# A change to a kernel

A Trainium2 kernel in raw Bass. Each change is traced through the code before it is run; then its result is given, and at the end why.

## The inputs

From the reference program:

~~~python
kernel_name = 'mk_xattn_ffn_d1_seqx_r8_70d7e3'
~~~

The reference program's inputs, by name, type and shape:

~~~text
x: float32 [128, 64, 128]
ctx_1024: float32 [128, 64, 128]
L0_xattn_W_diff: float32 [128, 128]
L0_xattn_b_diff: float32 [128]
L0_xattn_ln_g: float32 [128]
L0_xattn_ln_b: float32 [128]
L0_xattn_W1: float32 [512, 128]
L0_xattn_b1: float32 [512]
L0_xattn_W2: float32 [128, 512]
L0_xattn_b2: float32 [128]
L0_ffn_weight: float32 [128, 128]
L0_ffn_bias: float32 [128]
~~~

## The kernel

This version passes the check below. Parts that the changes do not touch are left out, as marked.

~~~python
from contextlib import ExitStack
import concourse.bass as bass
from concourse import mybir
F32 = mybir.dt.float32
F32R = mybir.dt.float32r
BF16 = mybir.dt.bfloat16
F16 = mybir.dt.float16
F8 = mybir.dt.float8e4
ALU = mybir.AluOpType
ACT = mybir.ActivationFunctionType
AX = mybir.AxisListType
P = 128
LN_EPS = 1e-5
PROB_EPS = 1e-8
TANH_GAIN, TANH_SHIFT = 0.499, 0.5
E4M3FN_MAX = 448.0
E4M3_SAFE = 128.0
class Chunk:
    def __init__(self, half, odd, lag, chunks):
        self.n = 2 * half + (odd - lag)
        self.pair = half + (odd - lag) // 2
        self.buf = (odd - lag) % 2
        self.live = not isinstance(half, int) or 0 <= self.n < chunks
def wait(eng, sem, count):
    if isinstance(count, int) and count <= 0:
        return
    eng.wait_ge(sem, count)
def is_chunk(k, n):
    return isinstance(k.n, int) and k.n == n
def run_steps(eng, chunks, last_lag, step):
    for n in range(chunks + last_lag):
        step(lambda lag, n=n: Chunk(n // 2, n % 2, lag, chunks))
def xattn_ffn_kernel(nc, x, ctx_in, W_diff, b_diff, ln_g, ln_b, W1, b1, W2, b2, Wf, bf, out):
    B, S, D = x.shape
    HID = W1.shape[0]
    HB = HID // P
    assert D == P and 2 * S == P
    T = B * S // P
    G = 4
    C = G * D
    NC = T // G
    EPW = 256
# ... lines 43 to 45 left out
    with ExitStack() as ctx:
        def sb(name, shape, dt=F32):
            return ctx.enter_context(nc.sbuf_tensor(name, shape, dt))
        def sem(name):
            return ctx.enter_context(nc.semaphore(name))
        bank = [ctx.enter_context(nc.psum_tensor(f"bank{i}", [P, 512], F32)) for i in range(8)]
        X = sb("X", [P, T * D])
        TQK = sb("TQK", [P, 2 * T * D])
        TQ = TQK[:, 0:T * D]
        TK = TQK[:, T * D:2 * T * D]
        F = sb("F", [P, T * D])
        PV = sb("PV", [P, T * (D + 1)])
        SUM = sb("SUM", [P, 2 * T])
        SUMQ, SUMK = SUM[:, 0:T], SUM[:, T:2 * T]
        NORM = sb("NORM", [P, 2 * T])
        RNORM = sb("RNORM", [P, 2 * T])
        GAINQ = sb("GAINQ", [P, T])
        GAINK = sb("GAINK", [P, T])
        HALFK = sb("HALFK", [P, T])
        SHIFT = sb("SHIFT", [P, T])
        NRATIO = sb("NRATIO", [P, T])
        LRATIO = sb("LRATIO", [P, T])
        VARF = NRATIO
        RSTDF = HALFK
        ident = sb("ident", [P, P])
        half_c = sb("half_c", [P, 1])
        pow_c = sb("pow_c", [P, 2 * G])
        eps_c = sb("eps_c", [P, 2 * G])
        WdT = sb("WdT", [P, D])
        W1h = sb("W1h", [P, HID], F32R)
        W1l = sb("W1l", [P, HID], F32R)
        b1c = sb("b1c", [P, HB])
        b1_raw = sb("b1_raw", [P, HB])
        W2T = sb("W2T", [P, HB * D])
        Wf_raw = sb("Wf_raw", [P, D])
        Wf8 = sb("Wf8", [P, D], F8)
        WfT = sb("WfT", [P, D], BF16)
        ident8 = sb("ident8", [P, P], F8)
        rows = sb("rows", [P, 5 * D])
        bd_r, b2_r, g_r, b_r, bf_r = (rows[:, i * D:(i + 1) * D] for i in range(5))
        sel = sb("sel", [P, P], F32R)
        bd_hl = sb("bd_hl", [P, D], F32R)
        row_mean = sb("row_mean", [P, 1])
        g_col = sb("g_col", [P, 1])
        b_col = sb("b_col", [P, 1])
        LN_c = sb("LN_c", [P, 4 * C])
        ctx_c = LN_c[:, 0:2 * C]
        q_c = sb("q_c", [P, 2 * C])
        vT_c = sb("vT_c", [P, 2 * C])
        diff_c, dT_c = q_c, vT_c
        lT_c = sb("lT_c", [P, 2 * C])
        E_c = sb("E_c", [P, 2 * C])
        hTh = sb("hTh", [P, 2 * C], F32R)
        hTl = sb("hTl", [P, 2 * C], F32R)
        xstat = sb("xstat", [P, 2 * G * 6])
        xmv = sb("xmv", [P, 2 * G * 2])
        xgap = sb("xgap", [P, 2 * G])
        xvar = sb("xvar", [P, 2 * G])
        xrstd = sb("xrstd", [P, 2 * G])
        nrden = sb("nrden", [P, 2 * G])
        sso = sb("sso", [P, 2 * G])
        ovar = sb("ovar", [P, 2 * G])
        orstd = sb("orstd", [P, 2 * G])
        hid_c = TQ[:, 0:2 * HB * C]
        h_c = q_c
        x1_c = vT_c
        xq_c = ctx_c[:, 0:C // 2].bitcast(F8)
        xqT_c = ctx_c[:, C:2 * C].bitcast(BF16)
        r16_c = LN_c[:, 2 * C:3 * C].bitcast(F16)
        Wd_raw = E_c[:, 0:D]
        W1_raw, W1u = LN_c[:, 2 * C:2 * C + HB * D], LN_c[:, 3 * C:3 * C + HID]
        W2_raw = lT_c[:, 0:HID]
        wq = [SUM[:, :], NORM[:, :], RNORM[:, :]]
        centre = E_c[:, D:2 * D]
        sel_raw = E_c[:, 2 * D:3 * D]
        VT_B, P_B = (bank[0], bank[7]), (bank[1], bank[2], bank[6])
        D_B, L_B, S_B, EP_B = bank[2], bank[3], (bank[4], bank[7]), ((bank[5], bank[6]), (bank[0], bank[1]))
        M1_B, M2_B, HT_B, XQ_B, FF_B = (bank[0], bank[1]), (bank[2], bank[3]), bank[4], bank[5], bank[6]
        def chunk(t, k, width=C):
            return t[:, bass.ds(k.n * width, width)] if not isinstance(k.n, int) else t[:, k.n * width:(k.n + 1) * width]
        def buf(t, k, width=C):
            return t[:, k.buf * width:(k.buf + 1) * width]
        def tile(t, k, i):
            return t[:, k.buf * C + i * D:k.buf * C + (i + 1) * D]
        def tanh_both(k):
            sides = TQK[:, :].rearrange("p (s c) -> p s c", s=2)
            at = k.n * C
            return sides[:, :, bass.ds(at, C)] if not isinstance(at, int) else sides[:, :, at:at + C]
        def ln_tile(side, k, i):
            at = (2 * k.buf + side) * C + i * D
            return LN_c[:, at:at + D]
        def tiles(ap):
            return ap.rearrange("p (t d) -> p t d", d=D)
        def per_tile(t, k, i=0, n=G):
            at = k.n * G + i
            return t[:, bass.ds(at, n)] if not isinstance(at, int) else t[:, at:at + n]
        def all_tile(t, k, i, width=D, stride=D):
            at = (k.n * G + i) * stride
            return t[:, bass.ds(at, width)] if not isinstance(at, int) else t[:, at:at + width]
        def over_tiles(row):
            return row.unsqueeze(1).broadcast_to([P, G, D])
        def over_features(col):
            return col.unsqueeze(2).broadcast_to([P, G, D])
        def pv_chunk(k):
            w = D + 1
            at = k.n * G * w
            ap = PV[:, bass.ds(at, G * w)] if not isinstance(at, int) else PV[:, at:at + G * w]
            return ap.rearrange("p (t w) -> p t w", w=w)[:, :, 0:D]
        wd_in, bd_in, rows_in, w_in, wf_in, consts = (
            sem("wd_in"), sem("bd_in"), sem("rows_in"), sem("w_in"), sem("wf_in"), sem("consts"))
        row_step, bd_ready, b1_ready = sem("row_step"), sem("bd_ready"), sem("b1_ready")
        br_in, sel_step, sel_ready, hl_step, bd_hl_ready = (
            sem("br_in"), sem("sel_step"), sem("sel_ready"), sem("hl_step"), sem("bd_hl_ready"))
        rows_ready, wd_ps, wd_sb, w_ps, w_sb = (
            sem("rows_ready"), sem("wd_ps"), sem("wd_sb"), sem("w_ps"), sem("w_sb"))
        b1_ps, w_done, wf_step, wf_q, wf_ps, wf_sb, fb_ready, e_zero = (
            sem("b1_ps"), sem("w_done"), sem("wf_step"), sem("wf_q"), sem("wf_ps"), sem("wf_sb"),
            sem("fb_ready"), sem("e_zero"))
        x_in = [sem(f"x_in{i}") for i in range(2)]
        ctx_sem = [sem(f"ctx_in{i}") for i in range(2)]
        x_bn, x_halves, x_terms = sem("x_bn"), sem("x_halves"), sem("x_terms")
        x_var, x_rstd, xb_ready = sem("x_var"), sem("x_rstd"), sem("xb_ready")
        q_ready, pb_ps, pq_ready = sem("q_ready"), sem("pb_ps"), sem("pq_ready")
        tanh_k, tanh_q = sem("tanh_k"), sem("tanh_q")
        vT_ps, vT_sb, P_ps, P_sb = sem("vT_ps"), sem("vT_sb"), sem("P_ps"), sem("P_sb")
        norm_step, halfk_ready, norms, lratio = sem("norm_step"), sem("halfk_ready"), sem("norms"), sem("lratio")
        kscaled = sem("kscaled")
        kpart, ln_ready, diff_ready, lr_ready = sem("kpart"), sem("ln_ready"), sem("diff_ready"), sem("lr_ready")
        dT_ps, dT_sb, lT_ps, lT_sb = sem("dT_ps"), sem("dT_sb"), sem("lT_ps"), sem("lT_sb")
        s_ps, e_ready, ep_ps, rden, f_ready = sem("s_ps"), sem("e_ready"), sem("ep_ps"), sem("rden"), sem("f_ready")
        fvar_ready, feps_ready = sem("fvar_ready"), sem("feps_ready")
        h_ready, hT_ps, hi_ready, lo_ready = sem("h_ready"), sem("hT_ps"), sem("hi_ready"), sem("lo_ready")
        m1_ps, gelu_ready, m2_ps, o_ready = sem("m1_ps"), sem("gelu_ready"), sem("m2_ps"), sem("o_ready")
        fln_ready, frstd, ovar_ready, oeps_ready, orstd_ready = (
            sem("fln_ready"), sem("frstd"), sem("ovar_ready"), sem("oeps_ready"), sem("orstd_ready"))
        xn_ready, x1_ready, x1_bn, x1_halves, x1_terms, x1_var, x1_rstd = (
            sem("xn_ready"), sem("x1_ready"), sem("x1_bn"), sem("x1_halves"), sem("x1_terms"), sem("x1_var"),
            sem("x1_rstd"))
        x1b_ready, xq_ready, xqT_ps, xqT_sb, ff_ps, r16_ready, y_ready = (
            sem("x1b_ready"), sem("xq_ready"), sem("xqT_ps"), sem("xqT_sb"), sem("ff_ps"), sem("r16_ready"),
            sem("y_ready"))
        stored = sem("stored")
        CONSTS = 8
        EARLY = NC - 2
        block = ctx.enter_context(nc.Block())
        @block.sync
        def _(sp):
            def load(k):
                wait(sp, tanh_k, k.n - 1)
                wait(sp, vT_ps, k.n - 1)
                sp.dma_start(tiles(buf(ctx_c, k)), ctx_d[k.n]).then_inc(ctx_sem[k.buf], 16)
                wait(sp, x_var, k.n - 1)
                sp.dma_start(tiles(chunk(X, k)), x_d[k.n]).then_inc(x_in[k.buf], 16)
            for n in range(2):
                load(Chunk(0, n, 0, NC))
            sp.dma_start(W1_raw.rearrange("p (j d) -> p j d", d=D),
                         W1.rearrange("(j p) d -> p j d", p=P)).then_inc(w_in, 16)
            sp.dma_start(W2_raw, W2).then_inc(w_in, 16)
            sp.dma_start(g_col[:, :], ln_g.unsqueeze(1), allow_slow_non_contiguous=True).then_inc(w_in, 16)
            sp.dma_start(b_col[:, :], ln_b.unsqueeze(1), allow_slow_non_contiguous=True).then_inc(w_in, 16)
            sp.dma_start(b1_raw[:, :], b1.rearrange("(j p) -> p j", p=P),
                         allow_slow_non_contiguous=True).then_inc(w_in, 16)
            for n in range(2, 4):
                load(Chunk(n // 2, n % 2, 0, NC))
            for row, vec in ((b2_r, b2), (g_r, ln_g), (bf_r, bf)):
                sp.dma_start(row, vec.unsqueeze(0).broadcast_to([P, D])).then_inc(rows_in, 16)
            sp.dma_start(Wf_raw[:, :], Wf).then_inc(wf_in, 16)
            for n in range(4, NC):
                load(Chunk(n // 2, n % 2, 0, NC))
            def store(k):
                wait(sp, y_ready, k.n + 1)
                sp.dma_start(out_d[k.n], tiles(chunk(F, k))).then_inc(stored, 16)
            for n in range(NC):
                store(Chunk(n // 2, n % 2, 0, NC))
            sp.wait_ge(stored, 16 * NC)
        @block.gpsimd
        def _(pool):
            pool.memset(ident[:, :], 0.0).then_inc(consts, 1)
            pool.wait_ge(consts, 1)
            pool.affine_select(out=ident[:, :], in_=ident[:, :], compare_op=ALU.not_equal, fill=1.0,
                               base=0, pattern=[[-1, P]], channel_multiplier=1).then_inc(consts, 1)
            pool.memset(pow_c[:, :], -0.5).then_inc(consts, 1)
            pool.wait_ge(consts, 3)
            pool.tensor_scalar(centre, ident[:, :], -1.0 / D, None, ALU.add).then_inc(consts, 1)
            pool.memset(eps_c[:, :], LN_EPS).then_inc(consts, 1)
            pool.tensor_copy(ident8[:, :], ident[:, :], saturate=False).then_inc(consts, 1)
            pool.memset(half_c[:, :], TANH_SHIFT).then_inc(consts, 1)
            pool.memset(PV[:, :].rearrange("p (t w) -> p t w", w=D + 1)[:, :, D:D + 1], -1.0).then_inc(consts, 1)
            def phase1(at):
# ... lines 235 to 240 left out
                if k.live:
                    pool.wait_ge(q_ready, k.n + 1)
                    if is_chunk(k, 0):
                        pool.wait_ge(br_in, 16)
                    pool.tensor_tensor(tiles(chunk(X, k)), tiles(chunk(X, k)), over_tiles(b_r),
                                       ALU.add).then_inc(xb_ready, 1)
                if is_chunk(k, 2):
                    pool.wait_ge(w_ps, 1)
                    pool.wait_ge(sel_ready, 1)
                    pool.memset(E_c[:, :], 0.0).then_inc(e_zero, 1)
            run_steps(pool, NC, 1, phase1)
            def phase2(at):
                k = at(0)
                if k.live:
                    wait(pool, dT_ps, k.n - 1)
                    if is_chunk(k, EARLY):
                        pool.wait_ge(norms, 2)
                    pool.tensor_tensor(tiles(buf(diff_c, k)), tiles(chunk(TK, k)),
                                       over_features(per_tile(GAINK, k)), ALU.mult).then_inc(kscaled, 1)
                    pool.wait_ge(kscaled, k.n + 1)
                    pool.tensor_tensor(tiles(buf(diff_c, k)), tiles(buf(diff_c, k)),
                                       over_features(per_tile(SHIFT, k)), ALU.add).then_inc(kpart, 1)
            pool.wait_ge(norms, 1)
            run_steps(pool, NC, 0, phase2)
            n = [0]
            def link(ins):
                n[0] += 1
                ins.then_inc(wf_step, 1)
                pool.wait_ge(wf_step, n[0])
            pool.wait_ge(wf_in, 16)
            link(pool.tensor_scalar(wq[0], Wf_raw[:, :], E4M3FN_MAX, -E4M3FN_MAX, ALU.min, ALU.max))
            link(pool.tensor_scalar(wq[1], wq[0], E4M3_SAFE, -E4M3_SAFE, ALU.min, ALU.max))
            link(pool.tensor_copy(Wf8[:, :], wq[1], saturate=False))
            link(pool.tensor_copy(wq[1], Wf8[:, :]))
            link(pool.tensor_scalar(wq[2], wq[0], 0.5, None, ALU.mult))
            link(pool.tensor_copy(Wf8[:, :], wq[2], saturate=False))
            link(pool.tensor_copy(wq[2], Wf8[:, :]))
            link(pool.tensor_scalar(wq[2], wq[2], 2.0, None, ALU.mult))
            link(pool.tensor_tensor(wq[0], wq[0], wq[0], ALU.mult))
            link(pool.tensor_scalar(wq[0], wq[0], E4M3_SAFE * E4M3_SAFE, None, ALU.is_gt))
            link(pool.tensor_tensor(wq[2], wq[2], wq[1], ALU.subtract))
            link(pool.tensor_tensor(wq[2], wq[2], wq[0], ALU.mult))
            pool.tensor_tensor(wq[1], wq[1], wq[2], ALU.add).then_inc(wf_q, 1)
            def phase3(at):
                k = at(4)
                if k.live:
                    pool.wait_ge(x1_ready, k.n + 1)
                    pool.tensor_tensor(tiles(chunk(F, k)), tiles(buf(x1_c, k)), over_tiles(bf_r),
                                       ALU.add).then_inc(x1b_ready, 1)
                k = at(2)
                if k.live:
                    pool.wait_ge(ovar_ready, k.n + 1)
                    wait(pool, xn_ready, k.n - 1)
                    pool.tensor_tensor(buf(ovar, k, G), buf(sso, k, G), eps_c[:, 0:G], ALU.add).then_inc(oeps_ready, 1)
                    pool.wait_ge(oeps_ready, k.n + 1)
                    pool.tensor_tensor(buf(orstd, k, G), buf(ovar, k, G), pow_c[:, 0:G], ALU.pow).then_inc(orstd_ready, 1)
                k = at(6)
                if k.live:
                    pool.wait_ge(r16_ready, k.n + 1)
                    pool.wait_ge(x1b_ready, k.n + 1)
                    pool.tensor_tensor(chunk(F, k), buf(r16_c, k), chunk(F, k), ALU.add).then_inc(y_ready, 1)
                k = at(0)
                if k.live:
                    pool.wait_ge(h_ready, k.n + 1)
                    pool.tensor_tensor(tiles(chunk(F, k)), tiles(chunk(F, k)), over_tiles(b2_r),
                                       ALU.add).then_inc(fb_ready, 1)
                k = at(3)
                if k.live:
                    pool.wait_ge(x1_var, k.n + 1)
                    wait(pool, xq_ready, k.n - 1)
                    pool.tensor_tensor(buf(xrstd, k, G), buf(xvar, k, G), pow_c[:, 0:G], ALU.pow).then_inc(x1_rstd, 1)
            late = slice(EARLY * G, NC * G)
            pool.wait_ge(fvar_ready, NC)
            pool.tensor_tensor(VARF[:, late], VARF[:, late], eps_c[:, :], ALU.add).then_inc(feps_ready, 1)
            pool.wait_ge(feps_ready, 1)
            pool.tensor_tensor(RSTDF[:, late], VARF[:, late], pow_c[:, :], ALU.pow).then_inc(frstd, 1)
            pool.wait_ge(rows_ready, 1)
            run_steps(pool, NC, 6, phase3)
        @block.scalar
        def _(act):
            act.dma_start(Wd_raw, W_diff).then_inc(wd_in, 16)
            act.dma_start(bd_r, b_diff.unsqueeze(0).broadcast_to([P, D])).then_inc(bd_in, 16)
            act.dma_start(b_r, ln_b.unsqueeze(0).broadcast_to([P, D])).then_inc(br_in, 16)
            act.wait_ge(wd_ps, 1)
            act.activation(WdT[:, :], bank[6][:, 0:D], ACT.Copy).then_inc(wd_sb, 1)
            def phase1(at):
                k = at(0)
                if k.live:
                    act.wait_ge(ctx_sem[k.buf], 16 * (k.pair + 1))
                    for i in range(G):
                        last = act.activation(all_tile(TK, k, i), tile(ctx_c, k, i), ACT.Tanh,
                                              accum_out=per_tile(SUMK, k, i, 1))
                    last.then_inc(tanh_k, 1)
                    act.wait_ge(vT_ps, k.n + 1)
                    wait(act, P_ps, k.n - 1)
                    act.activation(buf(vT_c, k), VT_B[k.buf][:, :], ACT.Copy).then_inc(vT_sb, 1)
                k = at(1)
                if k.live:
                    act.wait_ge(P_ps, k.n + 1)
                    if is_chunk(k, 0):
                        act.wait_ge(consts, CONSTS)
                    act.activation(pv_chunk(k), tiles(P_B[k.n % 3][:, :]), ACT.Copy).then_inc(P_sb, 1)
                k = at(2)
                if k.live:
                    act.wait_ge(q_ready, k.n + 1)
                    for i in range(G):
                        last = act.activation(all_tile(TQ, k, i), all_tile(F, k, i), ACT.Tanh,
                                              accum_out=per_tile(SUMQ, k, i, 1))
                    last.then_inc(tanh_q, 1)
                if is_chunk(k, 0):
# ... lines 351 to 354 left out
                    act.activation(W2T[:, :], bank[4][:, :], ACT.Copy).then_inc(w_sb, 1)
            run_steps(act, NC, 2, phase1)
            act.preload_act_table_set("natural_log_exp_and_others")
            def upper_half(h):
                act.wait_ge(hT_ps, h.n + 1)
                wait(act, m1_ps, HB * (h.n - 1))
                act.activation(buf(hTh, h), HT_B[:, :], ACT.Copy).then_inc(hi_ready, 1)
            def phase2(at):
# ... lines 363 to 372 left out
                if k.live:
                    act.wait_ge(s_ps, k.n + 1)
                    wait(act, ep_ps, k.n - 1)
                    for h in range(2):
                        rows_h = slice(h * S, (h + 1) * S)
                        last = act.activation(tiles(buf(E_c, k))[rows_h, :, rows_h],
                                              tiles(S_B[k.buf][:, :])[rows_h, :, rows_h],
                                              ACT.Exp, scale=-float(D) ** -0.5)
                    last.then_inc(e_ready, 1)
# ... lines 382 to 399 left out
                if is_chunk(k, EARLY - 1):
# ... lines 401 to 404 left out
                    act.activation(RSTDF[:, cols], VARF[:, cols], ACT.Exp, scale=-0.5).then_inc(frstd, 1)
            act.wait_ge(w_done, 1)
            act.wait_ge(b1_ready, 1)
            act.wait_ge(e_zero, 1)
            run_steps(act, NC, 3, phase2)
            def phase3(at):
                h, m, o, q = at(0), at(1), at(2), at(5)
                def gelu(j):
                    if m.live:
                        act.wait_ge(m1_ps, HB * m.n + (j + 1))
                        if j == 0:
                            wait(act, m2_ps, m.n - 1)
                        act.activation(buf(hid_c, m, HB * C)[:, j * C:(j + 1) * C], M1_B[j % 2][:, :], ACT.Gelu,
                                       bias=b1c[:, j:j + 1]).then_inc(gelu_ready, 1)
                gelu(0)
                gelu(1)
                if is_chunk(m, 0):
                    act.wait_ge(wf_ps, 1)
                    act.activation(WfT[:, :], bank[7][:, 0:D], ACT.Copy).then_inc(wf_sb, 1)
                if h.live and not is_chunk(h, 0):
                    upper_half(h)
                if o.live:
                    act.wait_ge(o_ready, o.n + 1)
                    wait(act, oeps_ready, o.n - 1)
                    for i in range(G):
                        last = act.activation(all_tile(TK, o, i), all_tile(F, o, i), ACT.Square,
                                              scale=float(D) ** -0.5,
                                              accum_out=sso[:, o.buf * G + i:o.buf * G + i + 1])
                    last.then_inc(ovar_ready, 1)
                gelu(2)
                gelu(3)
                if q.live:
                    act.wait_ge(xqT_ps, q.n + 1)
                    wait(act, ff_ps, q.n - 1)
                    act.activation(buf(xqT_c, q), XQ_B[:, :], ACT.Copy).then_inc(xqT_sb, 1)
                    act.wait_ge(ff_ps, q.n + 1)
                    wait(act, y_ready, q.n - 1)
                    act.activation(buf(r16_c, q), FF_B[:, :], ACT.Copy).then_inc(r16_ready, 1)
            run_steps(act, NC, 5, phase3)
        @block.vector
        def _(dve):
            def centre_row(row, steps_before):
                n = steps_before
                dve.tensor_reduce(row_mean[:, :], row, AX.X, ALU.add).then_inc(row_step, 1)
                dve.wait_ge(row_step, n + 1)
                dve.tensor_scalar(row_mean[:, :], row_mean[:, :], 1.0 / D, None, ALU.mult).then_inc(row_step, 1)
                dve.wait_ge(row_step, n + 2)
                return dve.tensor_scalar(row, row, row_mean[:, :], None, ALU.subtract)
            def split_row(row, hl, steps_before):
                n = steps_before
                dve.tensor_copy(hl, row).then_inc(hl_step, 1)
                dve.wait_ge(hl_step, n + 1)
                low = hl[S:P, :]
                return dve.tensor_tensor(low, row[S:P, :], low.bitcast(F32), ALU.subtract)
# ... lines 459 to 464 left out
            dve.wait_ge(bd_in, 16)
            centre_row(bd_r, 0).then_inc(bd_ready, 1)
            dve.wait_ge(bd_ready, 1)
            split_row(bd_r, bd_hl[:, :], 0).then_inc(bd_hl_ready, 1)
            def stats_terms(k, taken, halves):
                st = xstat[:, k.buf * G * 6:(k.buf + 1) * G * 6].rearrange("p (t s) -> p t s", s=6)
                mv = xmv[:, k.buf * G * 2:(k.buf + 1) * G * 2].rearrange("p (t s) -> p t s", s=2)
                gap = buf(xgap, k, G)
                dve.wait_ge(taken, k.n + 1)
                dve.tensor_tensor(mv, st[:, :, 1:3], st[:, :, 4:6], ALU.add)
                dve.tensor_tensor(gap, st[:, :, 1], st[:, :, 4], ALU.subtract).then_inc(halves, 1)
            def stats_halves(k, halves, terms):
                mv = xmv[:, k.buf * G * 2:(k.buf + 1) * G * 2].rearrange("p (t s) -> p t s", s=2)
                gap = buf(xgap, k, G)
                dve.wait_ge(halves, k.n + 1)
                dve.scalar_tensor_tensor(out=gap, in0=gap, scalar=0.25, in1=gap, op0=ALU.mult, op1=ALU.mult)
                dve.tensor_scalar(mv[:, :, 1], mv[:, :, 1], 1.0 / D, LN_EPS, ALU.mult, ALU.add)
                dve.tensor_scalar(mv[:, :, 0], mv[:, :, 0], 0.5, None, ALU.mult).then_inc(terms, 1)
            def stats_var(k, terms, done):
                mv = xmv[:, k.buf * G * 2:(k.buf + 1) * G * 2].rearrange("p (t s) -> p t s", s=2)
                dve.wait_ge(terms, k.n + 1)
                dve.tensor_tensor(buf(xvar, k, G), buf(xgap, k, G), mv[:, :, 1], ALU.add).then_inc(done, 1)
            def take_norms(first, end, part):
                cols, n = slice(first * G, end * G), 2 * part
# ... lines 489 to 491 left out
                dve.tensor_scalar(norm, sums, TANH_GAIN, TANH_SHIFT * D + PROB_EPS,
                                  ALU.mult, ALU.add).then_inc(norm_step, 1)
                dve.wait_ge(norm_step, n + 1)
                dve.reciprocal(rnorm, norm).then_inc(norm_step, 1)
# ... lines 496 to 504 left out
            def phase1(at):
                s, q, r = at(0), at(1), at(3)
                if s.live:
                    dve.wait_ge(x_in[s.buf], 16 * (s.pair + 1))
                    for i in range(G):
                        last = dve.bn_stats(xstat[:, (s.buf * G + i) * 6:(s.buf * G + i + 1) * 6], all_tile(X, s, i))
                    last.then_inc(x_bn, 1)
                if r.live:
                    dve.wait_ge(tanh_q, r.n + 1)
                    dve.wait_ge(pb_ps, r.n + 1)
                    dve.tensor_tensor(chunk(F, r), P_B[r.n % 3][:, :], chunk(F, r), ALU.add).then_inc(pq_ready, 1)
                if is_chunk(q, NC - 1):
                    dve.wait_ge(w_sb, 1)
                    dve.scalar_tensor_tensor(out=W1l[:, :], in0=bank[3][:, :], scalar=g_col[:, 0:1],
                                             in1=W1h[:, :].bitcast(F32), op0=ALU.mult,
                                             op1=ALU.subtract).then_inc(w_done, 1)
                if s.live:
                    wait(dve, q_ready, s.n - 1)
# ... lines 523 to 525 left out
                if q.live:
                    dve.wait_ge(x_rstd, q.n + 1)
                    for i in range(G):
                        m = (q.buf * G + i) * 2
                        last = dve.tensor_scalar(all_tile(F, q, i), all_tile(X, q, i), xmv[:, m:m + 1],
                                                 xrstd[:, q.buf * G + i:q.buf * G + i + 1], ALU.subtract, ALU.mult)
                    last.then_inc(q_ready, 1)
                if is_chunk(r, EARLY - 1):
                    take_norms(0, EARLY, 0)
                    dve.wait_ge(b1_ps, 1)
                    dve.tensor_tensor(b1c[:, :], bank[5][:, 0:HB], b1_raw[:, :], ALU.add).then_inc(b1_ready, 1)
            run_steps(dve, NC, 3, phase1)
            take_norms(EARLY, NC, 1)
            def take_h(h):
                wait(dve, hT_ps, h.n - 1)
                dve.tensor_tensor(tiles(buf(h_c, h)), tiles(chunk(F, h)), over_features(per_tile(RSTDF, h)),
                                  ALU.mult).then_inc(h_ready, 1)
            def phase2(at):
                k = at(0)
                if k.live:
                    dve.wait_ge(kpart, k.n + 1)
                    for i in range(G):
                        last = dve.scalar_tensor_tensor(out=tile(diff_c, k, i), in0=all_tile(TQ, k, i),
                                                        scalar=per_tile(GAINQ, k, i, 1),
                                                        in1=tile(diff_c, k, i), op0=ALU.mult, op1=ALU.add)
                    last.then_inc(diff_ready, 1)
                    dve.wait_ge(ln_ready, k.n + 1)
                    if is_chunk(k, 0):
                        dve.wait_ge(lratio, 1)
                    for i in range(G):
                        last = dve.scalar_tensor_tensor(out=ln_tile(1, k, i), in0=ln_tile(0, k, i),
                                                        scalar=per_tile(LRATIO, k, i, 1), in1=ln_tile(1, k, i),
                                                        op0=ALU.add, op1=ALU.subtract)
                    last.then_inc(lr_ready, 1)
                k = at(2)
                if k.live:
# ... lines 562 to 568 left out
                    for i in range(G):
                        ep = EP_B[k.buf][i // 2][:, (i % 2) * EPW:(i % 2) * EPW + D]
                        last = dve.scalar_tensor_tensor(out=all_tile(F, k, i), in0=ep,
                                                        scalar=nrden[:, k.buf * G + i:k.buf * G + i + 1],
                                                        in1=all_tile(F, k, i), op0=ALU.mult, op1=ALU.add)
                    last.then_inc(f_ready, 1)
                if is_chunk(k, NC - 2):
                    dve.wait_ge(frstd, 1)
                    take_h(Chunk(0, 0, 0, NC))
                    dve.wait_ge(rows_in, 16 * 3)
                    centre_row(b2_r, 2).then_inc(rows_ready, 1)
            dve.wait_ge(pq_ready, NC)
            run_steps(dve, NC, 2, phase2)
            def output(o):
                if o.live:
                    dve.wait_ge(m2_ps, o.n + 1)
                    dve.wait_ge(fb_ready, o.n + 1)
                    dve.tensor_tensor(chunk(F, o), M2_B[o.buf][:, :], chunk(F, o), ALU.add).then_inc(o_ready, 1)
            def residual(x1):
                if x1.live:
                    dve.wait_ge(orstd_ready, x1.n + 1)
                    for i in range(G):
                        last = dve.scalar_tensor_tensor(out=all_tile(F, x1, i), in0=all_tile(F, x1, i),
                                                        scalar=orstd[:, x1.buf * G + i:x1.buf * G + i + 1],
                                                        in1=g_r, op0=ALU.mult, op1=ALU.mult)
                    last.then_inc(xn_ready, 1)
                    dve.wait_ge(xn_ready, x1.n + 1)
                    wait(dve, x1b_ready, x1.n - 1)
                    wait(dve, xq_ready, x1.n - 1)
                    dve.tensor_tensor(buf(x1_c, x1), chunk(X, x1), chunk(F, x1), ALU.add).then_inc(x1_ready, 1)
            def phase3(at):
                h, mlp, o, x1, q = at(0), at(1), at(2), at(3), at(4)
                if is_chunk(h, 2):
                    dve.wait_ge(frstd, 2)
                if h.live and not is_chunk(h, 0):
                    take_h(h)
                if mlp.live:
                    output(o)
                    residual(x1)
                else:
                    residual(x1)
                    output(o)
                if q.live:
                    wait(dve, xqT_ps, q.n - 1)
                    dve.wait_ge(x1_rstd, q.n + 1)
                if x1.live:
                    dve.wait_ge(x1_ready, x1.n + 1)
                    for i in range(G):
                        at_i = x1.buf * G + i
                        last = dve.bn_stats(xstat[:, at_i * 6:at_i * 6 + 6], tile(x1_c, x1, i))
                    last.then_inc(x1_bn, 1)
                if q.live:
                    for i in range(G):
                        m = (q.buf * G + i) * 2
                        last = dve.tensor_scalar(tile(xq_c, q, i), tile(x1_c, q, i), xmv[:, m:m + 1],
                                                 xrstd[:, q.buf * G + i:q.buf * G + i + 1],
                                                 ALU.subtract, ALU.mult, saturate=False)
                    last.then_inc(xq_ready, 1)
                if x1.live:
                    wait(dve, x1_rstd, x1.n - 1)
                    stats_terms(x1, x1_bn, x1_halves)
                if h.live:
                    dve.wait_ge(hi_ready, h.n + 1)
                    dve.tensor_tensor(buf(hTl, h), HT_B[:, :], buf(hTh, h).bitcast(F32),
                                      ALU.subtract).then_inc(lo_ready, 1)
                if x1.live:
                    stats_halves(x1, x1_halves, x1_terms)
                    stats_var(x1, x1_terms, x1_var)
            dve.wait_ge(xb_ready, NC)
            run_steps(dve, NC, 4, phase3)
        @block.tensor
        def _(pe):
            pe.wait_ge(consts, CONSTS)
            pe.wait_ge(wd_in, 16)
            pe.matmul(bank[6][:, 0:D], Wd_raw, centre, start=True, stop=True).then_inc(wd_ps, 1)
            def phase1(at):
                k = at(0)
                if k.live:
                    pe.wait_ge(ctx_sem[k.buf], 16 * (k.pair + 1))
                    wait(pe, vT_sb, k.n - 1)
                    for i in range(G):
                        last = pe.transpose(VT_B[k.buf][:, i * D:(i + 1) * D], tile(ctx_c, k, i), ident[:, :])
                    last.then_inc(vT_ps, 1)
                k = at(1)
                if k.live:
# ... lines 654 to 657 left out
                    for i in range(G):
                        last = pe.matmul(P_B[k.n % 3][:, i * D:(i + 1) * D], tile(vT_c, k, i), WdT[:, :],
                                         start=(i == 0), stop=False, skip_group_check=True)
                    last.then_inc(P_ps, 1)
                k = at(2)
                if k.live:
                    if is_chunk(k, 0):
                        pe.wait_ge(bd_hl_ready, 1)
                        pe.wait_ge(sel_ready, 1)
                    pe.wait_ge(P_sb, k.n + 1)
                    pe.matmul(P_B[k.n % 3][:, :], sel[:, :], over_tiles(bd_hl[:, :]), start=False, stop=True,
                              skip_group_check=True).then_inc(pb_ps, 1)
                k = at(1)
                if is_chunk(k, 1):
# ... lines 672 to 676 left out
                    last.then_inc(w_ps, 1)
            run_steps(pe, NC, 2, phase1)
            pe.wait_ge(w_sb, 1)
            for j in range(HB):
                last = pe.matmul(bank[5][:, j:j + 1], W1u[:, j * D:(j + 1) * D], b_col[:, :], start=True, stop=True)
            last.then_inc(b1_ps, 1)
            def phase2(at):
                k = at(2)
                if k.live:
                    pe.wait_ge(e_ready, k.n + 1)
                    wait(pe, f_ready, k.n - 1)
                    for i in range(G):
                        o = (i % 2) * EPW
                        last = pe.matmul(EP_B[k.buf][i // 2][:, o:o + D + 1], tile(E_c, k, i),
                                         all_tile(PV, k, i, D + 1, D + 1), start=True, stop=True)
                    last.then_inc(ep_ps, 1)
                k = at(1)
                if k.live:
# ... lines 695 to 697 left out
                    for i in range(G):
                        last = pe.matmul(S_B[k.buf][:, i * D:(i + 1) * D], tile(lT_c, k, i), tile(dT_c, k, i),
                                         start=True, stop=True)
                    last.then_inc(s_ps, 1)
                k = at(0)
                if k.live:
                    pe.wait_ge(diff_ready, k.n + 1)
                    wait(pe, dT_sb, k.n)
                    for i in range(G):
                        last = pe.transpose(D_B[:, i * D:(i + 1) * D], tile(diff_c, k, i), ident[:, :])
                    last.then_inc(dT_ps, 1)
                    pe.wait_ge(lr_ready, k.n + 1)
# ... lines 710 to 713 left out
            pe.wait_ge(pq_ready, NC)
            pe.wait_ge(w_done, 1)
            run_steps(pe, NC, 2, phase2)
            def phase3(at):
                h, m, q = at(0), at(1), at(5)
                def mlp1(j):
# ... lines 720 to 731 left out
                def mlp2(j):
                    if m.live:
                        if j == 0:
                            wait(pe, o_ready, m.n - 1)
                        pe.wait_ge(gelu_ready, HB * m.n + (j + 1))
                        for i in range(G):
                            last = pe.matmul(M2_B[m.buf][:, i * D:(i + 1) * D],
                                             buf(hid_c, m, HB * C)[:, j * C + i * D:j * C + (i + 1) * D],
                                             W2T[:, j * D:(j + 1) * D], start=(j == 0 and i == 0), stop=(j == HB - 1),
                                             skip_group_check=True)
                        if j == HB - 1:
                            last.then_inc(m2_ps, 1)
                mlp1(0)
                mlp1(1)
                if is_chunk(m, 0):
                    pe.wait_ge(wf_q, 1)
                    pe.transpose(bank[7][:, 0:D], wq[1], ident[:, :]).then_inc(wf_ps, 1)
                if q.live:
                    pe.wait_ge(xq_ready, q.n + 1)
                    wait(pe, xqT_sb, q.n)
                if h.live:
                    pe.wait_ge(h_ready, h.n + 1)
                    wait(pe, lo_ready, h.n)
                    wait(pe, hi_ready, h.n)
# ... lines 756 to 758 left out
                if q.live:
                    for i in range(G):
                        last = pe.matmul(XQ_B[:, i * D:(i + 1) * D], tile(xq_c, q, i), ident8[:, :],
                                         start=True, stop=True)
                    last.then_inc(xqT_ps, 1)
                mlp2(0)
                mlp1(2)
# ... lines 766 to 769 left out
                if q.live:
                    if is_chunk(q, 0):
                        pe.wait_ge(wf_sb, 1)
                    pe.wait_ge(xqT_sb, q.n + 1)
                    wait(pe, r16_ready, q.n)
                    for i in range(G):
                        last = pe.matmul(FF_B[:, i * D:(i + 1) * D], tile(xqT_c, q, i), WfT[:, :],
                                         start=True, stop=True)
                    last.then_inc(ff_ps, 1)
            pe.wait_ge(e_ready, NC)
            run_steps(pe, NC, 5, phase3)
_INS = ['x', 'ctx_1024', 'L0_xattn_W_diff', 'L0_xattn_b_diff', 'L0_xattn_ln_g', 'L0_xattn_ln_b', 'L0_xattn_W1',
        'L0_xattn_b1', 'L0_xattn_W2', 'L0_xattn_b2', 'L0_ffn_weight', 'L0_ffn_bias']
def kernel(**inputs):
# ... lines 784 to 789 left out
    for name in _INS:
        a = _np.ascontiguousarray(inputs[name])
        arrays[f"in_{name}_dram"] = a
        args.append(nc.dram_tensor(f"in_{name}_dram", a.shape, _mybir.dt.from_np(a.dtype), kind="ExternalInput").ap())
    shape = arrays["in_x_dram"].shape
    args.append(nc.dram_tensor("out_0_dram", shape, _mybir.dt.float32, kind="ExternalOutput").ap())
# ... lines 796 to 799 left out
~~~

## The check

Each version is built for the chip and then run in the instruction-level simulator with its race detector on. The run must end, and the outputs must be finite and agree with the reference within bounds. A version can fail by a data race, a semaphore race, a deadlock, NaN or inf, wrong values, a read of memory that it has not written, or a refusal by the build. The simulator fills memory that was never written with NaN and refuses most reads of bytes that still belong to an earlier tile.

## Change 1, to the kernel above

~~~diff
--- before.py
+++ after.py
@@ -77,12 +77,12 @@
         b1c = sb("b1c", [P, HB])
         b1_raw = sb("b1_raw", [P, HB])
         W2T = sb("W2T", [P, HB * D])
-        Wf_raw = sb("Wf_raw", [P, D])
         Wf8 = sb("Wf8", [P, D], F8)
         WfT = sb("WfT", [P, D], BF16)
         ident8 = sb("ident8", [P, P], F8)
         rows = sb("rows", [P, 5 * D])
         bd_r, b2_r, g_r, b_r, bf_r = (rows[:, i * D:(i + 1) * D] for i in range(5))
+        Wf_raw = bd_r
         sel = sb("sel", [P, P], F32R)
         bd_hl = sb("bd_hl", [P, D], F32R)
         row_mean = sb("row_mean", [P, 1])
@@ -108,7 +108,6 @@
         orstd = sb("orstd", [P, 2 * G])
         hid_c = TQ[:, 0:2 * HB * C]
         h_c = q_c
-        x1_c = vT_c
         xq_c = ctx_c[:, 0:C // 2].bitcast(F8)
         xqT_c = ctx_c[:, C:2 * C].bitcast(BF16)
         r16_c = LN_c[:, 2 * C:3 * C].bitcast(F16)
@@ -158,9 +157,11 @@
             sem("br_in"), sem("sel_step"), sem("sel_ready"), sem("hl_step"), sem("bd_hl_ready"))
         rows_ready, wd_ps, wd_sb, w_ps, w_sb = (
             sem("rows_ready"), sem("wd_ps"), sem("wd_sb"), sem("w_ps"), sem("w_sb"))
-        b1_ps, w_done, wf_step, wf_q, wf_ps, wf_sb, fb_ready, e_zero = (
+        b1_ps, w_done, wf_step, wf_q, wf_ps, wf_sb, e_zero = (
             sem("b1_ps"), sem("w_done"), sem("wf_step"), sem("wf_q"), sem("wf_ps"), sem("wf_sb"),
-            sem("fb_ready"), sem("e_zero"))
+            sem("e_zero"))
+        b2_added = [sem(f"b2_added{i}") for i in range(2)]
+        bf_added = [sem(f"bf_added{i}") for i in range(2)]
         x_in = [sem(f"x_in{i}") for i in range(2)]
         ctx_sem = [sem(f"ctx_in{i}") for i in range(2)]
         x_bn, x_halves, x_terms = sem("x_bn"), sem("x_halves"), sem("x_terms")
@@ -181,9 +182,8 @@
         xn_ready, x1_ready, x1_bn, x1_halves, x1_terms, x1_var, x1_rstd = (
             sem("xn_ready"), sem("x1_ready"), sem("x1_bn"), sem("x1_halves"), sem("x1_terms"), sem("x1_var"),
             sem("x1_rstd"))
-        x1b_ready, xq_ready, xqT_ps, xqT_sb, ff_ps, r16_ready, y_ready = (
-            sem("x1b_ready"), sem("xq_ready"), sem("xqT_ps"), sem("xqT_sb"), sem("ff_ps"), sem("r16_ready"),
-            sem("y_ready"))
+        xq_ready, xqT_ps, xqT_sb, ff_ps, r16_ready, y_ready = (
+            sem("xq_ready"), sem("xqT_ps"), sem("xqT_sb"), sem("ff_ps"), sem("r16_ready"), sem("y_ready"))
         stored = sem("stored")
         CONSTS = 8
         EARLY = NC - 2
@@ -209,9 +209,10 @@
                 load(Chunk(n // 2, n % 2, 0, NC))
             for row, vec in ((b2_r, b2), (g_r, ln_g), (bf_r, bf)):
                 sp.dma_start(row, vec.unsqueeze(0).broadcast_to([P, D])).then_inc(rows_in, 16)
-            sp.dma_start(Wf_raw[:, :], Wf).then_inc(wf_in, 16)
             for n in range(4, NC):
                 load(Chunk(n // 2, n % 2, 0, NC))
+            sp.wait_ge(bd_hl_ready, 1)
+            sp.dma_start(Wf_raw, Wf).then_inc(wf_in, 16)
             def store(k):
                 wait(sp, y_ready, k.n + 1)
                 sp.dma_start(out_d[k.n], tiles(chunk(F, k))).then_inc(stored, 16)
@@ -268,7 +269,7 @@
                 ins.then_inc(wf_step, 1)
                 pool.wait_ge(wf_step, n[0])
             pool.wait_ge(wf_in, 16)
-            link(pool.tensor_scalar(wq[0], Wf_raw[:, :], E4M3FN_MAX, -E4M3FN_MAX, ALU.min, ALU.max))
+            link(pool.tensor_scalar(wq[0], Wf_raw, E4M3FN_MAX, -E4M3FN_MAX, ALU.min, ALU.max))
             link(pool.tensor_scalar(wq[1], wq[0], E4M3_SAFE, -E4M3_SAFE, ALU.min, ALU.max))
             link(pool.tensor_copy(Wf8[:, :], wq[1], saturate=False))
             link(pool.tensor_copy(wq[1], Wf8[:, :]))
@@ -282,11 +283,10 @@
             link(pool.tensor_tensor(wq[2], wq[2], wq[0], ALU.mult))
             pool.tensor_tensor(wq[1], wq[1], wq[2], ALU.add).then_inc(wf_q, 1)
             def phase3(at):
-                k = at(4)
-                if k.live:
-                    pool.wait_ge(x1_ready, k.n + 1)
-                    pool.tensor_tensor(tiles(chunk(F, k)), tiles(buf(x1_c, k)), over_tiles(bf_r),
-                                       ALU.add).then_inc(x1b_ready, 1)
+                k = at(0)
+                if k.live:
+                    pool.wait_ge(h_ready, k.n + 1)
+                    pool.dma_start(tiles(chunk(F, k)), over_tiles(b2_r), accum_op=ALU.add).then_inc(b2_added[k.buf], 16)
                 k = at(2)
                 if k.live:
                     pool.wait_ge(ovar_ready, k.n + 1)
@@ -294,16 +294,10 @@
                     pool.tensor_tensor(buf(ovar, k, G), buf(sso, k, G), eps_c[:, 0:G], ALU.add).then_inc(oeps_ready, 1)
                     pool.wait_ge(oeps_ready, k.n + 1)
                     pool.tensor_tensor(buf(orstd, k, G), buf(ovar, k, G), pow_c[:, 0:G], ALU.pow).then_inc(orstd_ready, 1)
-                k = at(6)
-                if k.live:
-                    pool.wait_ge(r16_ready, k.n + 1)
-                    pool.wait_ge(x1b_ready, k.n + 1)
-                    pool.tensor_tensor(chunk(F, k), buf(r16_c, k), chunk(F, k), ALU.add).then_inc(y_ready, 1)
-                k = at(0)
-                if k.live:
-                    pool.wait_ge(h_ready, k.n + 1)
-                    pool.tensor_tensor(tiles(chunk(F, k)), tiles(chunk(F, k)), over_tiles(b2_r),
-                                       ALU.add).then_inc(fb_ready, 1)
+                k = at(4)
+                if k.live:
+                    pool.wait_ge(xq_ready, k.n + 1)
+                    pool.dma_start(tiles(chunk(F, k)), over_tiles(bf_r), accum_op=ALU.add).then_inc(bf_added[k.buf], 16)
                 k = at(3)
                 if k.live:
                     pool.wait_ge(x1_var, k.n + 1)
@@ -315,7 +309,7 @@
             pool.wait_ge(feps_ready, 1)
             pool.tensor_tensor(RSTDF[:, late], VARF[:, late], pow_c[:, :], ALU.pow).then_inc(frstd, 1)
             pool.wait_ge(rows_ready, 1)
-            run_steps(pool, NC, 6, phase3)
+            run_steps(pool, NC, 4, phase3)
         @block.scalar
         def _(act):
             act.dma_start(Wd_raw, W_diff).then_inc(wd_in, 16)
@@ -582,7 +576,7 @@
             def output(o):
                 if o.live:
                     dve.wait_ge(m2_ps, o.n + 1)
-                    dve.wait_ge(fb_ready, o.n + 1)
+                    dve.wait_ge(b2_added[o.buf], 16 * (o.pair + 1))
                     dve.tensor_tensor(chunk(F, o), M2_B[o.buf][:, :], chunk(F, o), ALU.add).then_inc(o_ready, 1)
             def residual(x1):
                 if x1.live:
@@ -593,11 +587,14 @@
                                                         in1=g_r, op0=ALU.mult, op1=ALU.mult)
                     last.then_inc(xn_ready, 1)
                     dve.wait_ge(xn_ready, x1.n + 1)
-                    wait(dve, x1b_ready, x1.n - 1)
-                    wait(dve, xq_ready, x1.n - 1)
-                    dve.tensor_tensor(buf(x1_c, x1), chunk(X, x1), chunk(F, x1), ALU.add).then_inc(x1_ready, 1)
+                    dve.tensor_tensor(chunk(F, x1), chunk(X, x1), chunk(F, x1), ALU.add).then_inc(x1_ready, 1)
+            def result(y):
+                if y.live:
+                    dve.wait_ge(r16_ready, y.n + 1)
+                    dve.wait_ge(bf_added[y.buf], 16 * (y.pair + 1))
+                    dve.tensor_tensor(chunk(F, y), buf(r16_c, y), chunk(F, y), ALU.add).then_inc(y_ready, 1)
             def phase3(at):
-                h, mlp, o, x1, q = at(0), at(1), at(2), at(3), at(4)
+                h, mlp, o, x1, q, y = at(0), at(1), at(2), at(3), at(4), at(6)
                 if is_chunk(h, 2):
                     dve.wait_ge(frstd, 2)
                 if h.live and not is_chunk(h, 0):
@@ -615,12 +612,12 @@
                     dve.wait_ge(x1_ready, x1.n + 1)
                     for i in range(G):
                         at_i = x1.buf * G + i
-                        last = dve.bn_stats(xstat[:, at_i * 6:at_i * 6 + 6], tile(x1_c, x1, i))
+                        last = dve.bn_stats(xstat[:, at_i * 6:at_i * 6 + 6], all_tile(F, x1, i))
                     last.then_inc(x1_bn, 1)
                 if q.live:
                     for i in range(G):
                         m = (q.buf * G + i) * 2
-                        last = dve.tensor_scalar(tile(xq_c, q, i), tile(x1_c, q, i), xmv[:, m:m + 1],
+                        last = dve.tensor_scalar(tile(xq_c, q, i), all_tile(F, q, i), xmv[:, m:m + 1],
                                                  xrstd[:, q.buf * G + i:q.buf * G + i + 1],
                                                  ALU.subtract, ALU.mult, saturate=False)
                     last.then_inc(xq_ready, 1)
@@ -634,8 +631,9 @@
                 if x1.live:
                     stats_halves(x1, x1_halves, x1_terms)
                     stats_var(x1, x1_terms, x1_var)
+                result(y)
             dve.wait_ge(xb_ready, NC)
-            run_steps(dve, NC, 4, phase3)
+            run_steps(dve, NC, 6, phase3)
         @block.tensor
         def _(pe):
             pe.wait_ge(consts, CONSTS)
~~~

### Trace

1. Hunks in order.
   - `Wf_raw` becomes an alias of `bd_r`, the first D columns of `rows`.
   - `x1_c` is dropped.
   - `fb_ready` and `x1b_ready` are dropped. `b2_added[2]` and `bf_added[2]`, indexed by chunk parity, are added.
   - The `Wf` load moves behind all loads and behind `bd_hl_ready`. The first `wq` line drops its slice.
   - Pool phase3: the `b2_r` and `bf_r` additions become accumulating DMAs into `chunk(F, k)`, at lags 0 and 4. The lag-6 sum leaves Pool, which now runs with last lag 4.
   - DVE: `output` waits on `b2_added`. `residual` writes F and loses its `x1b_ready` and `xq_ready` waits. `result` at lag 6 is new. `bn_stats` and the quantising `tensor_scalar` read F. The last lag is 6.

2. Alias of `bd_r`. The printed readers are `centre_row(bd_r, 0)` and `split_row(bd_r, ...)`. The split's copy is closed by `dve.wait_ge(hl_step, n + 1)`, and its subtract increments `bd_hl_ready`. SP executes `sp.wait_ge(bd_hl_ready, 1)` before the Wf load, and Pool reads after `wf_in` 16. The bytes are [P, D] fp32 in both roles. SP's new wait depends only on `bd_in` and early DVE work. The order holds as far as the printed lines show.

3. Are the DMAs legal? Both are issued from `pool`, fp32 to fp32, SBUF to SBUF, with partition as dim 0. The Trainium skill's DMA page ties accumulation to SWDGE, which is the GpSimd queue, and lets a source repeat, so the step-0 broadcast stands. The destination names each element once. `b2_r` is centred before `rows_ready`, and `bf_r` has landed by then because DVE waited for `rows_in` 48 first. Both sources are ready.

4. Data on F. For chunk 0, `take_h` reads F and increments `h_ready`, and Pool waits for 1 before the b2 accumulate. `output(0)` is meant to wait for its arrival. ACT squares F after `o_ready`, and the residual rewrites it after `orstd_ready`, which descends from `ovar_ready`. The bf accumulate waits for `xq_ready`, whose producer is the last DVE reader of that chunk. The `bn_stats` reads precede it through the awaited `x1_bn`. Intended access order is sound if the two DMA waits truly identify their DMA.

5. Does losing `wait(dve, xq_ready, x1.n - 1)` expose `xmv`? For chunk 0, xq is issued in DVE step 4. `stats_terms` for chunk 2 writes the same half in step 5. Between them stands `dve.wait_ge(xn_ready, x1.n + 1)` with value 3, on DVE work issued after xq 0 on a strict FIFO queue. Pool's write of `xrstd` keeps `wait(pool, xq_ready, k.n - 1)`. This one is covered.

6. Can two b2 DMAs share one semaphore in flight? Chunks 0 and 2 both use `b2_added[0]`.
   - Pool step 0: waits `h_ready` 1 and issues DMA 0, +16.
   - Pool step 1: issues DMA 1 on `b2_added[1]`.
   - Pool step 2: the lag-0 block comes first. It waits `h_ready` 3 and issues DMA 2 on `b2_added[0]`.
   - DVE step 2: `take_h(h)` for chunk 2 increments `h_ready` to 3. Only afterwards does `output(o)` for chunk 0 run `dve.wait_ge(b2_added[o.buf], 16 * (o.pair + 1))`, which is 16.

   No earlier printed wait touches `b2_added`; `output` is the only waiter. `take_h(2)` itself waits for `hT_ps` 1, meaning the transposes of chunk 0, which read `h_c` and not F. `frstd` 2 comes from Pool's late computation before its phase3. DVE's step-1 `hi_ready` wait follows ACT copies of those transposes. None follows from DMA 0's completion.

7. Could Pool's own earlier work order it? In step 1 all blocks but lag 0 are dead (lag 2 is chunk -1). In step 2 the `ovar_ready` wait for chunk 0 comes after the issue. So DMA 2 may be started with DMA 0 still open.

8. What does the wait then mean? The DMA page says 16 engines finish independently, each adding 1, and that two DMAs in flight on one semaphore can fill each other's count. It also says two DMAs on one queue are not ordered in completion. The wait for 16 can therefore be met by, say, 12 increments of DMA 0 and 4 of DMA 2, leaving parts of F chunk 0 still to be accumulated. `output(0)` would then overlap the DMA's read-modify-write. The first defect is in the increment assignment.

9. A middle trip: chunk n at step n+2. Pool issues DMA n+2 after `h_ready` n+3, which DVE gives before `output(n)`. At n = 1, DMA 3 on `b2_added[1]` relates to DMA 1 the same way. For n ≥ 1 the waits behind `take_h(n+2)` include `output(n-1)`, whose chunk has the other parity. At the tail, chunk NC-1's DMA is the last of its parity. Its wait takes the full total and is exact, while chunk NC-3's is not.

10. `bf_added`. Chunk 0's DMA is issued at Pool step 4, after `xq_ready` 1. Chunk 2's is issued at Pool step 6, after `xq_ready` 3, which DVE gives in its step 6. `result(y)` for chunk 0 is the last call of DVE step 6, after that xq. Again the only waiter comes behind the event that allows the second increment, and the same flaw exists here.

11. Contrast with the loads. `load(2)` waits `tanh_k` 1 and `vT_ps` 1, whose producers had waited for `ctx_sem[0]` 16, so two loads of one parity never overlap. The `x_var` wait does the same for X. The new DMAs lack such a link.

12. Deadlock check. Pool step s lag 4 waits for `xq_ready` s-3, given by DVE step s. That needs `x1_rstd` from Pool step s-1 and `orstd_ready` from Pool step s-1. `result(s-6)` needs `r16_ready` from ACT step s-1, fed by xq of DVE step s-1. ACT's `wait(act, y_ready, q.n - 1)` at step 7 for q = 2 needs `y_ready` 1 from DVE step 6. No cycle is seen; part of `mlp1` and PE's phase3 is left out.

13. Weighing. Alias, legality, `xmv` and wait cycles close. The parity semaphores do not: `b2_added[0]` is met first, at `output(0)`, where the wait for 16 can be satisfied by increments of DMA 0 and DMA 2. This missing order follows from program structure on every schedule, whereas an actual overlap on F needs particular timing. The forecast is a report of a semaphore race on `b2_added`, with a data race on F only as its possible consequence.

Verdict before the run: it fails with a semaphore race (chance of passing: 8 in 100).

### Result

The version failed with a semaphore race.

~~~text
SemaphoreRace: DVE (I-2173) waits for semaphore $126 b2_added0 >= 16, which can be met by Pool (I-361) (incremented it to 16) and also by Pool (I-365) (incremented it to 32): on hardware the wait may pass after either.
~~~

## Trying a fix

Step 6 found it: I-361 and I-365 are likely DMA 0 and DMA 2 on `b2_added0`, and `output(0)` waits for 16. Step 10 names the same slip on `bf_added`. Pool must see the previous DMA of that parity complete before issuing the next, on both pairs.

~~~diff
--- before.py
+++ after.py
@@ -287,4 +287,5 @@
                 if k.live:
                     pool.wait_ge(h_ready, k.n + 1)
+                    wait(pool, b2_added[k.buf], 16 * k.pair)
                     pool.dma_start(tiles(chunk(F, k)), over_tiles(b2_r), accum_op=ALU.add).then_inc(b2_added[k.buf], 16)
                 k = at(2)
@@ -298,4 +299,5 @@
                 if k.live:
                     pool.wait_ge(xq_ready, k.n + 1)
+                    wait(pool, bf_added[k.buf], 16 * k.pair)
                     pool.dma_start(tiles(chunk(F, k)), over_tiles(bf_r), accum_op=ALU.add).then_inc(bf_added[k.buf], 16)
                 k = at(3)
~~~

Before a DMA of pair p, Pool waits for 16 * p, which only the p earlier DMAs of that parity can supply. Its increments are thus ordered after those that the DVE wait counts, which is enough even if that DVE wait has not yet passed. Pair 0 skips the wait. The new waits need only DMAs already issued, so they close no cycle. What remains is a hidden fault on F or in left-out lines; a pass is likely. Chance of passing: 89 in 100.

The patched version passed the check.

The pass confirms that both pairs are ordered in the simulator; the patched version was not run on a chip. It cures the fault: each DMA's increments now follow those counted before it, and `b2_added` and `bf_added` keep two semaphores each. Given up is the overlap of two same-parity DMAs, and Pool's later blocks queue behind the new waits. The two hunks were tested only together, so the need for the `bf_added` one rests on reading. No further printed place needs mending.

## Why change 1 failed

The deciding rule is in the message and on the Trainium skill's DMA page, which reports stale data on trn2 when two DMAs in flight share a semaphore. Before the change, `fb_ready` and `x1b_ready` were raised by Pool's own additions in one FIFO queue, one increment each. A chip could add to F before the bias has landed and lose an addition; not run.

The trace in hindsight. The trace's forecast was right. Step 6 decided it, and step 8 gave the rule. Step 12 is false in "fed by xq of DVE step s-1": for chunk s-6 the quantising at lag 4 runs in DVE step s-2; only PE and ACT, at lag 5, handle it in step s-1. The conclusion of step 12 stands. Step 10's second fault, on `bf_added`, is not in the message; the patched version has it repaired. The pass settles, for the simulator, the doubts on alias, operands and deadlock. Steps 2 and 12 rested partly on left-out lines.

To carry over. When DMAs get semaphores by chunk parity, check that the next DMA on a semaphore is admitted only after the consumer's wait for the previous one, or after the previous one's full count has arrived. Here the producer ran two chunks ahead of that wait with only two semaphores; a wait by the issuing engine on the earlier count supplied the order.
